# A change to a kernel

A Trainium2 kernel in raw Bass. Each change is traced through the code before it is run; then its result is given, and at the end why.

## The inputs

From the reference program:

~~~python
kernel_name = 'mk_conv_seq_d2_conv_nhwc64_f43b41'
~~~

The reference program's inputs, by name, type and shape:

~~~text
x: float32 [8, 64, 64, 64]
L0_conv_wf: float32 [64, 8]
L0_conv_bf: float32 [8]
L0_conv_wg: float32 [64, 8]
L0_conv_bg: float32 [8]
L0_conv_wh: float32 [64, 64]
L0_conv_bh: float32 [64]
L0_conv_gamma: float32 []
L1_conv_Wq: float32 [64, 64]
L1_conv_bq: float32 [64]
L1_conv_Wk: float32 [64, 64]
L1_conv_bk: float32 [64]
L1_conv_Wv: float32 [64, 64]
L1_conv_bv: float32 [64]
L1_conv_gamma: float32 [1]
~~~

## The kernel

This version passes the check below. Parts that the changes do not touch are left out, as marked.

~~~python
import math
from contextlib import ExitStack
import concourse.bass as bass
from concourse import mybir
F32 = mybir.dt.float32
F16 = mybir.dt.float16
BF16 = mybir.dt.bfloat16
I32 = mybir.dt.int32
ALU = mybir.AluOpType
ACT = mybir.ActivationFunctionType
AX_X = mybir.AxisListType.X
ds = bass.ds
P = 128
BANK = 512
EXPONENT_BITS = 0x7F800000
EXP_UP = 15
LOG_UP = EXP_UP * math.log(2.0)
HALF_TOP = 14
def attention_pair_kernel(nc, x, wf, bf, wg, bg, wh, bh, gamma0, wq, bq, wk, bk, wv, bv, gamma1, out):
    B, H, W, C = x.shape
    N = H * W
    CK = wf.shape[1]
    T = N // P
    C1 = C + 1
    NQ = N // BANK
    CH = 2 * BANK
    NCH = N // CH
    BPC = CH // P
    KS = 9 * CK
    KM = KS + 3
    MROW = 64
    GFW = 2 * CK
    PW = GFW + C
    VW = C + 1
    TR = BANK // P
    RND = T // TR
    RT = T // BPC
    ATN = N // BANK
    ATS = T * ATN
    U0 = 8
    U1 = 2 * NCH
    RING = 4
    LAG0 = 5
    LAG1 = 7
    STEPS0, STEPS1 = NCH * T, T * NCH
    TURN = 8
    HIGH = [{"act": [0, 1, 2, 4, 5, 6], "pool": [3, 7]}, {"act": [0, 1, 4, 5], "pool": [2, 6]}]
    LOW = [{"dve": [0, 2, 4], "pool": [1, 3, 5, 6, 7]}, {"pool": [0, 1, 2, 4, 5, 6]}]
    WHOLE = 3
    DVE_BEHIND = 1
    FREE_ST, FREE_A, FREE_E0, FREE_S1, FREE_E1 = 2, 2, U0, 2, U1
    FREE_LOW = RING
    FREE = 1
    EARLY = U0 // 4
    MROW_AFTER = 2
    TILES = BPC * ATN
    LINED_UP = T // U0 - 1
# ... lines 58 to 61 left out
    with ExitStack() as ctx:
        def sb(name, shape, dt):
            return ctx.enter_context(nc.sbuf_tensor(name, shape, dt))
        def sem(name):
            return ctx.enter_context(nc.semaphore(name))
        score_banks = ctx.enter_context(nc.psum_tensor("score_banks", [P, 4, BANK], F32))
        sum_banks = ctx.enter_context(nc.psum_tensor("sum_banks", [P, 4, BANK], F32))
# ... lines 69 to 115 left out
        v_scaled = sb("v_scaled", [P, 2, NCH, C], F32)
# ... lines 117 to 130 left out
        chunk_w = sb("chunk_w", [P, 2, NCH], F32)
# ... lines 132 to 134 left out
        inv_sum1 = sb("inv_sum1", [P, 2], F32)
        norm_w = sb("norm_w", [P, 2, NCH], F32)
# ... lines 137 to 139 left out
        xt_ps, xt_act, xt_dve = ([sem(f"{n}_{layer}") for layer in range(2)] for n in ("xt_ps", "xt_act", "xt_dve"))
        pj_ps, pj_act, pj_dve = sem("pj_ps"), sem("pj_act"), sem("pj_dve")
# ... lines 142 to 149 left out
        qk_ps, high_done, low_done = sem("qk_ps"), sem("high_done"), sem("low_done")
# ... lines 151 to 154 left out
        high_by = {"act": sem("high_by_act"), "pool": sem("high_by_pool")}
        low_by = {"dve": sem("low_by_dve"), "pool": sem("low_by_pool")}
        v_abs_ready, v_top_ready = ([sem(f"{n}_{layer}") for layer in range(2)] for n in ("v_abs_ready", "v_top_ready"))
        h_scale_ready = sem("h_scale_ready")
        h_scaled_ready, h_high_ready, h_low_ready = sem("h_scaled_ready"), sem("h_high_ready"), sem("h_low_ready")
        v_split_ready = sem("v_split_ready")
        pool_go = sem("pool_go")
        block = ctx.enter_context(nc.Block())
        N_W = 14
        def wait_x_tr(eng, image, layer):
            eng.wait_ge(xt_act[layer], (image + 1) * RT)
            eng.wait_ge(xt_dve[layer], (image + 1) * RT)
        def loads(image, early=False):
            return image + 1 if early else image * 2
        g_cols = g_tr[:, :, :].rearrange("k a n -> k (a n)")
        g_blocks = g_stack[:, :, :, :].rearrange("p a t c -> p (a t) c")
        def place(chunk):
            return chunk % (2 * NCH)
        def half_of_blocks(r, odd):
            return x_tr[0:C, r * CH:(r + 1) * CH].rearrange("c (k a n) -> c k a n", a=2, n=P)[:, :, odd, :]
        def part_done(table, sems, layer, image, t, u):
# ... lines 176 to 180 left out
            return sems[by], image * ((n[0] * STEPS0 + n[1] * STEPS1) // TURN) + before + t * n[layer] + rank
        def wait_high(eng, layer, image, t, u):
            eng.wait_ge(*part_done(HIGH, high_by, layer, image, t, u))
        def wait_low(eng, layer, image, t, u):
            done, count = part_done(LOW, low_by, layer, image, t, u)
            eng.wait_ge(done, count + FREE_LOW)
        def split_high(copy, slot, u):
            return copy(e_high[:, slot, :], probs[:, u % RING, :])
        def split_low(subtract, slot, u):
            return subtract(e_low[:, slot, :], probs[:, u % RING, :], e_high[:, slot, :], ALU.subtract)
        @block.sync
        def _(sp):
            def load(image, first_block):
                sp.dma_start(x_in[:, first_block:first_block + T, :], x_t[image]).then_inc(x_loaded, 16)
            for col, w_, b_ in ((0, wg, bg), (CK, wf, bf), (GFW, wh, bh)):
                n = w_.shape[1]
                sp.dma_start(w0[0:C, col:col + n], w_).then_inc(w_in, 16)
                sp.dma_start(w0[C:C1, col:col + n], b_.unsqueeze(0)).then_inc(w_in, 16)
            load(0, 0)
            for k, w_, b_ in ((0, wq, bq), (1, wk, bk)):
                sp.dma_start(w1[0:C, k, :], w_).then_inc(w_in, 16)
                sp.dma_start(w1[C:C1, k, :], b_.unsqueeze(0)).then_inc(w_in, 16)
            sp.dma_start(w1v[0:C, :], wv).then_inc(w_in, 16)
            sp.dma_start(w1v[C:C1, :], bv.unsqueeze(0)).then_inc(w_in, 16)
            sp.dma_start(gammas[:, 0:1], gamma0.partition_broadcast(P)).then_inc(w_in, 16)
            sp.dma_start(gammas[:, 1:2], gamma1.partition_broadcast(P)).then_inc(w_in, 16)
            sp.wait_ge(xt_ps[0], RT)
            load(1 % B, 0)
            sp.wait_ge(xt_ps[0], 2 * RT)
            load(0, BPC)
            with sp.Fori(0, B) as image:
                ahead, following = (image + 2) % B, (image + 1) % B
                sp.wait_ge(x_mid_ready, image * NCH + NCH - 1 + FREE)
                load(ahead, 0)
                sp.wait_ge(xt_ps[1], (image + 1) * RT)
                load(following, BPC)
                for j in range(NCH):
                    cols = slice(j * CH, (j + 1) * CH)
                    for part, done in ((k_high, high_done), (k_low, low_done)):
                        sp.wait_ge(done, 2 * (image * NQ + (j + 1) * (CH // BANK)))
                        sp.dma_start(part[0:C, cols], part[C:P, cols]).then_inc(k_copied[j], 16)
                for j in range(NCH):
                    sp.wait_ge(y_ready, image * NCH + j + 1 + FREE)
                    sp.dma_start(out_t[image, :, j * BPC:(j + 1) * BPC, :],
                                 x_mid[:, j * BPC:(j + 1) * BPC, :]).then_inc(y_stored, 16)
            sp.wait_ge(x_loaded, (3 + 2 * B) * 16)
            sp.wait_ge(y_stored, 16 * (NCH * B + FREE))
        @block.gpsimd
        def _(pool):
            nc.gpsimd.memset(ident[:], 0.0).then_inc(ident_zero, 1)
            pool.wait_ge(ident_zero, 1)
            nc.gpsimd.affine_select(out=ident[:], in_=ident[:], compare_op=ALU.not_equal, fill=1.0, base=0,
                                    pattern=[[-1, P]], channel_multiplier=1).then_inc(ident_f, 1)
            pool.wait_ge(ident_f, 1)
            nc.gpsimd.tensor_copy(ident_b[:], ident[:]).then_inc(ident_ready, 1)
            nc.gpsimd.memset(g_stack[:], 0.0).then_inc(const_ready, 1)
# ... lines 237 to 254 left out
            def largest_value(image, layer):
                pool.wait_ge(v_abs_ready[layer], image + 1)
                pool.sem_inc(pool_go, 1)
                nc.gpsimd.partition_all_reduce(v_top[:, layer:layer + 1], v_abs[:, layer:layer + 1], P,
                                               bass.bass_isa.ReduceOp.max).then_inc(v_top_ready[layer], 1)
            def split(layer, image, t, u):
# ... lines 261 to 263 left out
                if high:
                    pool.wait_ge(*((exp0_done, step + 1 + FREE_ST) if layer == 0 else (exp1_done, step + 1 + FREE_S1)))
                    pool.wait_ge(pv0_done if layer == 0 else pv1_done, step + 1)
                    pool.sem_inc(pool_go, 1)
                    split_high(lambda o, i: nc.gpsimd.tensor_scalar(o, i, 1.0, 0.0, ALU.mult, ALU.add), u, u
                               ).then_inc(high_by["pool"], 1)
                if low:
                    wait_high(pool, layer, image, t, u)
                    split_low(nc.gpsimd.tensor_tensor, u, u).then_inc(low_by["pool"], 1)
            def steps1(image, t):
                for u in range(U1):
                    split(1, image, t, u)
            def stack_g(image, par):
                for k in range(3):
                    pool.wait_ge(piece_ready, image * 3 + k + 1)
                    dst = g_stack[:, par, :, 3 * CK * k:3 * CK * (k + 1)].rearrange("p t (r c) -> p t r c", r=3)
                    src = piece[k][:, :, 0:CK].unsqueeze(2).to_broadcast([P, T, 3, CK])
                    one = ones_b[:, :].unsqueeze(2).unsqueeze(3).to_broadcast([P, T, 3, CK])
                    nc.gpsimd.tensor_tensor(dst, src, one, ALU.mult).then_inc(g_stacked, 1)
            def low_values(image, par, r):
                blocks = slice(r * BPC, (r + 1) * BPC)
                pool.wait_ge(h_high_ready, image * NCH + r + 1)
                nc.gpsimd.tensor_tensor(h_low[:, par, blocks, :], proj[:, blocks, GFW:PW],
                                        h_high[:, par, blocks, 0:C], ALU.subtract).then_inc(h_low_ready, 1)
# ... lines 288 to 292 left out
            with pool.Fori(0, B) as image:
                def steps0(q, t):
                    for u in range(U0):
                        split(0, image, q * (T // U0) + t, u)
                def residual(q):
                    pool.wait_ge(x_loaded, 16 * (2 * image + 3))
                    pool.wait_ge(y_stored, (image * NCH + FREE) * 16)
                    pool.wait_ge(att0_ready, image * NCH + q + 1 + FREE)
                    nc.gpsimd.tensor_tensor(x_mid[:, ds(q * BPC, BPC), :], att0[:, :, :],
                                            x_in[:, ds(q * BPC + BPC, BPC), :], ALU.add).then_inc(x_mid_ready, 1)
# ... lines 303 to 316 left out
                    low_values(image + 2, par, r)
                with pool.Fori(0, T // 2) as t:
                    steps1(image, t)
        @block.tensor
        def _(pe):
            def transposes(image, layer, src):
                for r in range(RT):
                    if layer == 1:
                        pe.wait_ge(x_mid_ready, image * NCH + r + 1 + FREE)
                    for k in range(BPC // 2):
                        t = r * BPC + 2 * k
                        mm = nc.tensor.transpose(score_banks[:, r, k * P:(k + 1) * P],
                                                 src[:, t:t + 2, :].rearrange("p a c -> p (a c)"), ident[:, :])
                    mm.then_inc(xt_ps[layer], 1)
            def project0(image, early):
                pe.wait_ge(x_loaded, 16 * loads(image, early))
                transposes(image, 0, x_in)
                wait_x_tr(pe, image, 0)
                pe.wait_ge(h_low_ready, image * NCH + FREE)
                for r in range(RND):
                    if r >= 4:
                        pe.wait_ge(pj_act if r % 2 == 0 else pj_dve, image * (RND // 2) + (r - 4) // 2 + 1)
                    for k in range(TR):
                        t = r * TR + k
                        mm = nc.tensor.matmul(score_banks[:, r % 4, k * P:k * P + PW], x_tr[:, t * P:(t + 1) * P],
                                              w0[:, :], start=True, stop=True)
                    mm.then_inc(pj_ps, 1)
                pe.wait_ge(pj_act, (image + 1) * (RND // 2))
                pe.wait_ge(pj_dve, (image + 1) * (RND // 2))
            def transpose_stacks(image, par, rounds=range(NCH)):
                for r in rounds:
                    for src, stacked, used, ready, which in ((f_stack, f_stacked, ft_sb, ft_ps, 0),
                                                             (g_stack, g_stacked, gt_sb, gt_ps, 1)):
                        if r == 0:
                            pe.wait_ge(stacked, (image + 1) * 3)
                        if r >= 2:
                            pe.wait_ge(used, image * NCH + r - 1)
                        bank = sum_banks[0:KM, 2 * (r % 2) + which, :].bitcast(BF16)
                        rows = KM if which == 0 else KS
                        for k in range(BPC):
                            t = r * BPC + k
                            blk = src[:, t, 0:rows] if which == 0 else src[:, par, t, 0:rows]
                            mm = nc.tensor.transpose(bank[0:rows, k * P:(k + 1) * P], blk, ident_b[:, :])
                        mm.then_inc(ready, 1)
            def max_pass_tiles(ahead, blk, js):
                image, par, q = ahead
                for j in js:
                    pe.wait_ge(a_used, image * ATS + q * TILES + blk * ATN + j + 1)
                    nc.tensor.matmul(sum_banks[:, 2 + j % 2, :], g_tr[0:KS, par, ds(q * CH + blk * P, P)],
                                     f_tr[0:KS, par, j * BANK:(j + 1) * BANK], start=True, stop=True).then_inc(a_ready, 1)
            def max_rows(ahead, tiles_ahead):
                image, par, q = ahead
# ... lines 369 to 374 left out
            def scores0(image, par, q, i, u):
                step = image * NCH * T + q * T + i
                pe.wait_ge(exp0_done, step + 1)
                for h in range(2):
                    mm = nc.tensor.matmul(score_banks[:, 2 * (u % 2) + h, :], f_tr[0:KM, par, ds(i * P, P)],
# ... lines 380 to 389 left out
            def open_sums(banks):
                for j in range(banks):
                    nc.tensor.matmul(sum_banks[:, j, :], zeros[:, :],
                                     zeros[:, :].unsqueeze(1).to_broadcast([P, BANK // P, P]), start=True, stop=True,
                                     skip_group_check=True)
            def values0(image, par, q, t, u):
                t, u = t + u // U0, u % U0
                i = t * U0 + u
                wait_low(pe, 0, image, q * (T // U0) + t, u)
                products(u, lambda n: (n // 4, (n % 4) * VW), VW, VW,
                         h_high[:, par, i, :], h_low[:, par, i, :]).then_inc(pv0_done, 1)
            def pair(u):
                return range(2 * (u % 4), 2 * (u % 4) + 2)
            def first_steps0(image, par, q, behind, ahead):
                with pe.Fori(0, 1) as t:
                    first_turn0(image, par, q, behind, ahead, t)
            def first_turn0(image, par, q, behind, ahead, t):
                if behind is None:
                    pe.wait_ge(exp1_done, image * STEPS1 + FREE_S1)
# ... lines 409 to 423 left out
            def other_steps0(image, par, q, ahead, ahead2):
                def steps(t, last):
                    for u in range(U0):
                        late = last and u == MROW_AFTER + 1
                        tiles = (ahead2, u // 4, pair(u)) if last else (ahead, EARLY + t * EARLY + u // 4, pair(u))
                        scores0(image, par, q, t * U0 + u, u)
                        if not late:
                            max_pass_tiles(*tiles)
                        values0(image, par, q, t, u - LAG0)
                        if last and u == MROW_AFTER:
                            max_rows(ahead, 2 * (MROW_AFTER + 1))
                        if late:
                            pe.wait_ge(mrow_sb, image * NCH + q + 2)
                            max_pass_tiles(*tiles)
                with pe.Fori(1, LINED_UP) as t:
                    steps(t, False)
                with pe.Fori(LINED_UP, LINED_UP + 1) as t:
                    steps(t, True)
            def scores1(image, i, k, u):
                pe.wait_ge(exp1_done, image * STEPS1 + k + 1)
                for h in range(2):
                    col = (u % NCH) * CH + h * BANK
                    bank = score_banks[:, 2 * (u % 2) + h, :]
                    nc.tensor.matmul(bank, q_split[:, ds(i * P, P)], k_high[:, col:col + BANK], start=True, stop=False)
                    mm = nc.tensor.matmul(bank, q_split[:, ds(i * P, P)], k_low[:, col:col + BANK],
                                          start=False, stop=True)
                mm.then_inc(s_ready, 1)
# ... lines 451 to 462 left out
                    return
                wait_low(pe, 1, image, t, u)
                products(u, lambda n: (j, n * C), C, C, v_high[:, u // NCH, j, :],
                         v_low[:, u // NCH, j, :]).then_inc(pv1_done, 1)
            pe.wait_ge(ident_ready, 1)
            pe.wait_ge(const_ready, 10)
            pe.wait_ge(w_in, 16 * N_W)
            with pe.Fori(0, 2) as image:
                project0(image, True)
                transpose_stacks(image, image % 2)
                pe.wait_ge(ft_sb, (image + 1) * NCH)
                pe.wait_ge(gt_sb, (image + 1) * NCH)
            for chunk, blocks in ((0, BPC), (1, EARLY)):
                with pe.Fori(0, blocks) as blk:
                    max_pass_tiles((0, 0, chunk), blk, range(ATN))
            max_rows((0, 0, 0), EARLY * ATN)
            with pe.Fori(0, B) as image:
                par, next_par = image % 2, (image + 1) % 2
                first_steps0(image, par, 0, None, (image, par, 1))
                with pe.Fori(0, NCH - 2) as q:
                    other_steps0(image, par, q, (image, par, q + 1), (image, par, q + 2))
                    first_steps0(image, par, q + 1, q, (image, par, q + 2))
                other_steps0(image, par, NCH - 2, (image, par, NCH - 1), (image + 1, next_par, 0))
                first_steps0(image, par, NCH - 1, NCH - 2, (image + 1, next_par, 0))
                other_steps0(image, par, NCH - 1, (image + 1, next_par, 0), (image + 1, next_par, 1))
                for u in range(U0 - LAG0, U0):
                    values0(image, par, NCH - 1, LINED_UP, u)
                pe.wait_ge(exp0_done, (image + 1) * NCH * T + FREE_ST)
                project0(image + 2, False)
                transposes(image, 1, x_mid)
                wait_x_tr(pe, image, 1)
                for r in range(NCH):
                    for k in range(BPC):
                        t = r * BPC + k
                        mm = nc.tensor.matmul(score_banks[:, r, k * C:(k + 1) * C], x_tr[:, t * P:(t + 1) * P],
                                              w1v[:, :], start=True, stop=True)
                    mm.then_inc(v1_ps, 1)
                    if r == NCH - 2:
                        pe.wait_ge(bound_sent, image + 1)
                        nc.tensor.matmul(sum_banks[:, 0, 0:1], bound_in[:, :].to_broadcast([C1, P]), ones[:, :],
                                         start=True, stop=True).then_inc(bound_ps, 1)
                pe.wait_ge(w1s_ready, image + 1)
                pe.wait_ge(mrow_sb, (image + 1) * NCH + 1)
                pe.wait_ge(att0_ready, (image + 1) * NCH + FREE)
                pe.wait_ge(a_used, ((image + 1) * NCH + 1) * TILES + EARLY * ATN + FREE_A)
                for c in range(NQ):
                    if c < 4:
                        pe.wait_ge(v1_sb, image * NCH + c + 1)
                    else:
                        pe.wait_ge(low_done, 2 * (image * NQ + c - 3))
                    nc.tensor.matmul(score_banks[:, c % 4, :], w1s[:, :], x_tr[:, c * BANK:(c + 1) * BANK],
                                     start=True, stop=True).then_inc(qk_ps, 1)
                pe.wait_ge(low_done, 2 * (image + 1) * NQ)
                def steps1(t, first):
                    for u in range(U1):
                        if first and u < NCH:
                            pe.wait_ge(k_copied[u], 32 * (image + 1))
                        scores1(image, t * 2 + u // NCH, t * U1 + u, u)
                        if first and 0 < u <= NCH:
                            transpose_stacks(image + 2, par, [u - 1])
                        if first and u == LAG1:
                            pe.wait_ge(ft_sb, (image + 3) * NCH)
                            pe.wait_ge(gt_sb, (image + 3) * NCH)
                            open_sums(NCH)
                        if not first or u >= LAG1:
                            values1(image, t, u - LAG1)
# ... lines 529 to 534 left out
        def _(act):
            def transposed(image, layer):
                for r in range(RT):
                    act.wait_ge(xt_ps[layer], image * RT + r + 1)
                    nc.scalar.copy(half_of_blocks(r, 0), score_banks[0:C, r, :].rearrange("c (k n) -> c k n", n=P)
                                   ).then_inc(xt_act[layer], 1)
            def max_rows(chunk):
                act.wait_ge(mrow_ps, chunk + 1)
                nc.scalar.copy(g_cols[MROW:KM, ds(place(chunk) * CH, CH)].rearrange("p (a n) -> p a n", a=2),
                               sum_banks[MROW:KM, 2:4, :]).then_inc(mrow_sb, 1)
            def chunk0(image, q):
                def steps(t, last):
                    for u in range(U0):
                        step = image * NCH * T + q * T + t * U0 + u
                        act.wait_ge(st_ready, step + 1)
                        wait_low(act, 0, image, q * (T // U0) + t, u - RING)
                        nc.scalar.activation(probs[:, u % RING, :].rearrange("p (a n) -> p a n", a=2),
                                             score_banks[:, 2 * (u % 2):2 * (u % 2) + 2, :],
                                             ACT.Exp, bias=log_up[:, 0:1]).then_inc(exp0_done, 1)
                        if u in HIGH[0]["act"]:
                            act.wait_ge(exp0_done, step + 1 + FREE_ST)
                            act.wait_ge(pv0_done, step + 1)
                            split_high(nc.scalar.copy, u, u).then_inc(high_by["act"], 1)
                        if last and u == MROW_AFTER:
                            max_rows(image * NCH + q + 1)
                with act.Fori(0, LINED_UP) as t:
                    steps(t, False)
                steps(LINED_UP, True)
            def project0(image):
                transposed(image, 0)
                for r in range(0, RND, 2):
                    act.wait_ge(pj_ps, image * RND + r + 1)
                    nc.scalar.copy(proj[:, r * TR:(r + 1) * TR, 0:PW],
                                   score_banks[:, r % 4, :].rearrange("p (k n) -> p k n", k=TR)[:, :, 0:PW]
                                   ).then_inc(pj_act, 1)
            def stack_f(image):
                for k in range(3):
                    act.wait_ge(piece_ready, image * 3 + k + 1)
                    dst = f_stack[:, :, 0:KS].rearrange("p t (r k c) -> p t r k c", r=3, k=3)[:, :, :, k, :]
                    src = piece[k][:, :, CK:GFW].unsqueeze(2).to_broadcast([P, T, 3, CK])
                    nc.scalar.copy(dst, src).then_inc(f_stacked, 1)
            def transposed_f(image, par, rounds=range(NCH)):
                for r in rounds:
                    act.wait_ge(ft_ps, image * NCH + r + 1)
                    nc.scalar.copy(f_tr[0:KM, par, r * CH:(r + 1) * CH],
                                   sum_banks[0:KM, 2 * (r % 2), :].bitcast(BF16)).then_inc(ft_sb, 1)
            def scale_values(image, r):
                blocks = slice(r * BPC, (r + 1) * BPC)
                act.wait_ge(h_scale_ready, image + 1)
                nc.scalar.activation(proj[:, blocks, GFW:PW], proj[:, blocks, GFW:PW], ACT.Copy,
                                     scale=v_up[:, 0:1]).then_inc(h_scaled_ready, 1)
            def high_values(image, par, r):
                blocks = slice(r * BPC, (r + 1) * BPC)
                act.wait_ge(h_scaled_ready, image * NCH + r + 1)
                nc.scalar.copy(h_high[:, par, blocks, 0:C], proj[:, blocks, GFW:PW]).then_inc(h_high_ready, 1)
# ... lines 590 to 596 left out
                for r in range(NCH):
                    high_values(image, image % 2, r)
            max_rows(0)
            with act.Fori(0, B) as image:
                par = image % 2
                with act.Fori(0, NCH) as q:
                    chunk0(image, q)
                project0(image + 2)
                transposed(image, 1)
                stack_f(image + 2)
                for r in range(NCH):
                    act.wait_ge(v1_ps, image * NCH + r + 1)
                    nc.scalar.copy(v1[:, r * BPC:(r + 1) * BPC, :],
                                   score_banks[:, r, :].rearrange("p (k c) -> p k c", k=BPC)).then_inc(v1_sb, 1)
                for c in range(NQ):
                    act.wait_ge(qk_ps, image * NQ + c + 1)
                    for dst, rows in ((q_split, slice(0, C)), (k_high, slice(C, P))):
                        nc.scalar.copy(dst[rows, c * BANK:(c + 1) * BANK], score_banks[rows, c % 4, :]
                                       ).then_inc(high_done, 1)
                    if c % 2 == 0:
                        scale_values(image + 2, c // 2)
                    else:
                        high_values(image + 2, par, c // 2)
                def steps1(t, first):
                    for u in range(U1):
                        step = image * STEPS1 + t * U1 + u
                        act.wait_ge(bias_ready, step + 1)
                        if u % 4 == WHOLE:
                            act.wait_ge(pv1_done, step + 1)
                            dst = e_whole[:, u // 4, :]
                        else:
                            wait_low(act, 1, image, t, u - RING)
                            dst = probs[:, u % RING, :]
                        nc.scalar.activation(dst.rearrange("p (a n) -> p a n", a=2),
                                             score_banks[:, 2 * (u % 2):2 * (u % 2) + 2, :],
                                             ACT.Exp, bias=exp_bias[:, u:u + 1], scale=down[:, 0:1],
                                             accum_out=part_sum[:, u // NCH, u % NCH:u % NCH + 1]
                                             ).then_inc(exp1_done, 1)
                        if u in HIGH[1]["act"]:
                            act.wait_ge(exp1_done, step + 1 + FREE_S1)
                            act.wait_ge(pv1_done, step + 1)
                            split_high(nc.scalar.copy, u, u).then_inc(high_by["act"], 1)
                        if u % NCH == NCH - 1:
                            par = u // NCH
                            act.wait_ge(below_ready, image * T + t * 2 + par + 1)
                            nc.scalar.activation(chunk_w[:, par, :], below_max[:, par, :], ACT.Exp
                                                 ).then_inc(chunk_w_ready, 1)
                        if first and 0 < u <= NCH:
                            transposed_f(image + 2, image % 2, [u - 1])
                steps1(0, True)
                with act.Fori(1, T // 2) as t:
                    steps1(t, False)
        @block.vector
        def _(dve):
            class Chain:
                base, n = 0, 0
                def link(self, ins):
                    ins.then_inc(dve_step, 1)
                    self.n += 1
                    dve.wait_ge(dve_step, self.base + self.n)
            chain = Chain()
            nc.vector.memset(x_tr[C:C1, :], 1.0).then_inc(const_ready, 1)
            nc.vector.memset(x_abs[C:C1, :], 1.0).then_inc(const_ready, 1)
            dve.wait_ge(w_in, 16 * N_W)
            chain.link(nc.vector.tensor_reduce(w_row[:, :], w1[:, :, :], mybir.AxisListType.XY, ALU.add,
                                               apply_absolute_value=True))
            START = chain.n
            LINK_PIECES, LINK_MAX, LINK_ATT = 6, 4, 2
            LINK_BOUND, LINK_CHUNK, LINK_BELOW, LINK_W = 13, 1, 1, 5
            LINK_BLOCK = NCH * LINK_CHUNK + LINK_BELOW + LINK_W
            L0 = NCH * (LINK_MAX + LINK_ATT)
            BETWEEN = LINK_PIECES + LINK_BOUND
            PER_IMAGE = L0 + BETWEEN + T * LINK_BLOCK
            def transposed(image, layer):
                for r in range(RT):
                    dve.wait_ge(xt_ps[layer], image * RT + r + 1)
                    nc.vector.tensor_copy(half_of_blocks(r, 1), score_banks[C:P, r, :]
                                          .rearrange("c (k n) -> c k n", n=P)).then_inc(xt_dve[layer], 1)
            def block_max(chunk, blk, js):
                for j in js:
                    dve.wait_ge(a_ready, chunk * TILES + blk * ATN + j + 1)
                    nc.vector.reduce_max(tile_max[:, blk, j:j + 1], sum_banks[:, 2 + j % 2, :], AX_X
                                         ).then_inc(a_used, 1)
            def steps0(image, q, t, chunk, first_block, behind=None):
                for u in range(U0):
                    block_max(chunk, first_block + u // 4, range(2 * (u % 4), 2 * (u % 4) + 2))
                    if behind is not None and u == LAG0:
                        attention0(image, image % 2, behind)
                    for half in range(2):
                        if u - DVE_BEHIND - half in LOW[0]["dve"]:
                            low0(image, q * (T // U0) + t, u - DVE_BEHIND - half, half)
            def other_steps0(image, q):
                ahead = image * NCH + q + 1
                with dve.Fori(1, LINED_UP) as t:
                    steps0(image, q, t, ahead, EARLY + t * EARLY)
                split_max(ahead)
                steps0(image, q, LINED_UP, ahead + 1, 0)
            def low0(image, t, u, half):
                if half == 0:
                    wait_high(dve, 0, image, t, u)
                part = slice(half * BANK, (half + 1) * BANK)
                ins = nc.vector.tensor_tensor(e_low[:, u, part], probs[:, u % RING, part], e_high[:, u, part], ALU.subtract)
                if half == 1:
                    ins.then_inc(low_by["dve"], 1)
            def image_scale(image, layer, extra, gam_down):
                col = slice(layer, layer + 1)
                dve.wait_ge(v_top_ready[layer], image + 1)
                chain.link(nc.vector.tensor_scalar(v_top1[:, col], v_top[:, col], 2.0 ** -100, None, ALU.max))
                chain.link(nc.vector.tensor_scalar(v_pow2[:, col].bitcast(I32), v_top1[:, col].bitcast(I32),
                                                   EXPONENT_BITS, None, ALU.bitwise_and))
# ... lines 707 to 712 left out
                else:
                    chain.link(up_)
            def split_max(chunk):
                dve.wait_ge(a_used, (chunk + 1) * TILES + FREE_A)
                blocks = ds(place(chunk) * BPC, BPC)
                chain.link(nc.vector.reduce_max(row_max0[:, :], tile_max[:, :, :], AX_X))
# ... lines 719 to 724 left out
            def attention0(image, par, q):
                dve.wait_ge(pv0_done, image * NCH * T + (q + 1) * T + FREE_E0)
                dve.wait_ge(x_mid_ready, image * NCH + q + FREE)
                sums = sum_banks[:, 0:2, 0:4 * VW].rearrange("p a (k c) -> p a k c", c=VW)
                chain.link(nc.vector.reciprocal(inv_sum0[:, :, :], sums[:, :, :, C]))
                chain.link(nc.vector.tensor_scalar(inv_gam0[:, :, :], inv_sum0[:, :, :], gam_down0[:, ds(par, 1)], None, ALU.mult))
                nc.vector.tensor_tensor(att0[:, :, :].rearrange("p (a k) c -> p a k c", a=2), sums[:, :, :, 0:C],
                                        inv_gam0[:, :, :].unsqueeze(3).to_broadcast([P, 2, BPC // 2, C]),
                                        ALU.mult).then_inc(att0_ready, 1)
            def rebase(value):
                chain.base, chain.n = value, 0
            def project0(image):
                transposed(image, 0)
                for r in range(1, RND, 2):
                    dve.wait_ge(pj_ps, image * RND + r + 1)
                    nc.vector.tensor_copy(proj[:, r * TR:(r + 1) * TR, 0:PW],
                                          score_banks[:, r % 4, :].rearrange("p (k n) -> p k n", k=TR)[:, :, 0:PW]
                                          ).then_inc(pj_dve, 1)
            def pieces(image):
                dve.wait_ge(pj_dve, (image + 1) * (RND // 2))
                dve.wait_ge(pj_act, (image + 1) * (RND // 2))
                src = proj[:, :, 0:GFW]
                for k in range(3):
                    nc.vector.tensor_copy(piece[k][:, :, :], src).then_inc(piece_ready, 1)
                    if k < 2:
                        dve.wait_ge(piece_ready, image * 3 + k + 1)
                        chain.link(nc.vector.tensor_tensor(src, src, piece[k][:, :, :], ALU.subtract))
            def largest_h():
                nc.vector.tensor_reduce(v_abs[:, 0:1], proj[:, :, GFW:PW], mybir.AxisListType.XY, ALU.max,
                                        apply_absolute_value=True).then_inc(v_abs_ready[0], 1)
            def transposed_g(image, par, rounds=range(NCH)):
                for r in rounds:
                    dve.wait_ge(gt_ps, image * NCH + r + 1)
                    nc.vector.tensor_copy(g_tr[0:KS, par, r * CH:(r + 1) * CH],
                                          sum_banks[0:KS, 2 * (r % 2) + 1, :].bitcast(BF16)).then_inc(gt_sb, 1)
# ... lines 760 to 769 left out
            with dve.Fori(0, BPC) as blk:
                block_max(0, blk, range(ATN))
            split_max(0)
            with dve.Fori(0, EARLY) as blk:
                block_max(1, blk, range(ATN))
            START += 2 * LINK_PIECES + LINK_MAX
            with dve.Fori(0, B) as image:
                start = image * PER_IMAGE + START
                par = image % 2
                steps0(image, 0, 0, image * NCH + 1, EARLY)
                with dve.Fori(0, NCH - 1) as q:
                    rebase(start + q * (LINK_MAX + LINK_ATT))
                    other_steps0(image, q)
                    steps0(image, q + 1, 0, image * NCH + q + 2, EARLY, q)
                    assert chain.n == LINK_MAX + LINK_ATT
                rebase(start + L0 - LINK_MAX - LINK_ATT)
                other_steps0(image, NCH - 1)
                attention0(image, par, NCH - 1)
                rebase(start + L0)
                project0(image + 2)
                pieces(image + 2)
                transposed(image, 1)
                wait_x_tr(dve, image, 1)
                chain.link(nc.vector.tensor_reduce(x_abs[0:C, :], x_tr[0:C, :], AX_X, ALU.max, apply_absolute_value=True))
                nc.vector.tensor_tensor(bound_in[:, :], x_abs[:, :], w_row[:, :], ALU.mult).then_inc(bound_sent, 1)
                dve.wait_ge(bound_ps, image + 1)
                chain.link(nc.vector.tensor_scalar(bound[:, :], sum_banks[:, 0, 0:1], 2.0 ** -100, None, ALU.max))
                chain.link(nc.vector.tensor_scalar(pow2[:, :].bitcast(I32), bound[:, :].bitcast(I32), EXPONENT_BITS,
                                                   None, ALU.bitwise_and))
                chain.link(nc.vector.reciprocal(inv_pow2[:, :], pow2[:, :]))
                chain.link(nc.vector.tensor_scalar(up[:, :], inv_pow2[:, :], 2.0 ** HALF_TOP, None, ALU.mult))
                chain.link(nc.vector.tensor_scalar(down1[:, :], pow2[:, :], 2.0 ** -HALF_TOP, None, ALU.mult))
                chain.link(nc.vector.tensor_tensor(down[:, :], down1[:, :], down1[:, :], ALU.mult))
                chain.link(nc.vector.tensor_scalar(neg_down[:, :], down[:, :], -1.0, None, ALU.mult))
                nc.vector.tensor_scalar(w1s[:, :], w1[:, :, :].rearrange("p a c -> p (a c)"), up[0:C1, 0:1], None,
# ... lines 805 to 807 left out
                nc.vector.tensor_reduce(v_abs[:, 1:2], v1[:, :, :], mybir.AxisListType.XY, ALU.max,
                                        apply_absolute_value=True).then_inc(v_abs_ready[1], 1)
                image_scale(image + 2, 0, 0, gam_down0[:, ds(par, 1)])
                for c in range(NQ):
                    dve.wait_ge(high_done, 2 * (image * NQ + c + 1))
                    cols = slice(c * BANK, (c + 1) * BANK)
                    nc.vector.tensor_tensor(q_split[C:P, cols], score_banks[0:C, c % 4, :], q_split[0:C, cols],
                                            ALU.subtract).then_inc(low_done, 1)
                    nc.vector.tensor_tensor(k_low[C:P, cols], score_banks[C:P, c % 4, :], k_high[C:P, cols],
                                            ALU.subtract).then_inc(low_done, 1)
                image_scale(image, 1, -EXP_UP, gam_down1[:, :])
                assert chain.n == BETWEEN
                def weigh_chunks(i, par):
                    dve.wait_ge(chunk_w_ready, image * T + i + 1)
                    dve.wait_ge(exp1_done, image * STEPS1 + (i + 1) * NCH + FREE_S1)
                    chain.link(nc.vector.tensor_tensor_reduce(
                        out=part_scr[:, :], in0=part_sum[:, par, :], in1=chunk_w[:, par, :], scale=1.0, scalar=0.0,
                        op0=ALU.mult, op1=ALU.add, accum_out=row_sum1[:, par:par + 1]))
                    chain.link(nc.vector.reciprocal(inv_sum1[:, par:par + 1], row_sum1[:, par:par + 1]))
                    chain.link(nc.vector.tensor_scalar(norm_w[:, par, :], chunk_w[:, par, :], inv_sum1[:, par:par + 1],
                                                       v_up[:, 1:2], ALU.mult, ALU.mult))
                def weigh_values(i, par):
                    dve.wait_ge(pv1_done, image * NCH * T + i * NCH + FREE_E1 - NCH)
                    chain.link(nc.vector.tensor_tensor(v_scaled[:, par, :, :],
                                                       v1[:, i, :].unsqueeze(1).to_broadcast([P, NCH, C]),
                                                       norm_w[:, par, :].unsqueeze(2).to_broadcast([P, NCH, C]), ALU.mult))
                def split_values(par):
                    chain.link(nc.vector.tensor_copy(v_high[:, par, :, :], v_scaled[:, par, :, :]))
                    nc.vector.tensor_tensor(v_low[:, par, :, :], v_scaled[:, par, :, :], v_high[:, par, :, :],
                                            ALU.subtract).then_inc(v_split_ready, 1)
                def steps1(t, first):
                    for u in range(U1):
                        k = image * NCH * T + t * U1 + u
                        par, j = u // NCH, u % NCH
                        dve.wait_ge(s_ready, k + 1)
                        chain.link(nc.vector.reduce_max(chunk_max[:, par, j:j + 1],
                                                        score_banks[:, 2 * (u % 2):2 * (u % 2) + 2, :]
                                                        .rearrange("p a n -> p (a n)"), AX_X))
                        nc.vector.tensor_scalar(exp_bias[:, u:u + 1], chunk_max[:, par, j:j + 1], neg_down[:, 0:1],
                                                LOG_UP, ALU.mult, ALU.add).then_inc(bias_ready, 1)
                        if j == NCH - 1:
                            chain.link(nc.vector.reduce_max(row_max1[:, par:par + 1], chunk_max[:, par, :], AX_X))
                            nc.vector.tensor_scalar(below_max[:, par, :], chunk_max[:, par, :],
                                                    row_max1[:, par:par + 1], down[:, 0:1], ALU.subtract, ALU.mult
                                                    ).then_inc(below_ready, 1)
                        if first and 0 < u <= NCH:
                            transposed_g(image + 2, image % 2, [u - 1])
                        if not (first and par == 0):
                            if j == 0:
                                weigh_chunks(t * 2 + par - 1, 1 - par)
                            elif j == 1:
                                weigh_values(t * 2 + par - 1, 1 - par)
                            elif j == 2:
                                split_values(1 - par)
                main = start + L0 + BETWEEN
                rebase(main)
                steps1(0, True)
                with dve.Fori(1, T // 2) as t:
                    rebase(main + t * (2 * LINK_BLOCK) - LINK_W)
                    steps1(t, False)
                    assert chain.n == 2 * LINK_BLOCK
                rebase(start + PER_IMAGE - LINK_W)
                weigh_chunks(T - 1, 1)
                weigh_values(T - 1, 1)
                split_values(1)
                dve.wait_ge(pv1_done, (image + 1) * NCH * T + FREE_E1)
                for j in range(NCH):
                    blocks = slice(j * BPC, (j + 1) * BPC)
                    nc.vector.scalar_tensor_tensor(
                        out=x_mid[:, blocks, :].rearrange("p k c -> p (k c)"), in0=sum_banks[:, j, :],
                        scalar=gam_down1[:, :], in1=x_mid[:, blocks, :].rearrange("p k c -> p (k c)"),
                        op0=ALU.mult, op1=ALU.add).then_inc(y_ready, 1)
_INS = ['x', 'L0_conv_wf', 'L0_conv_bf', 'L0_conv_wg', 'L0_conv_bg', 'L0_conv_wh', 'L0_conv_bh', 'L0_conv_gamma',
        'L1_conv_Wq', 'L1_conv_bq', 'L1_conv_Wk', 'L1_conv_bk', 'L1_conv_Wv', 'L1_conv_bv', 'L1_conv_gamma']
def kernel(**inputs):
# ... lines 883 to 888 left out
    for name in _INS:
        a = _np.ascontiguousarray(inputs[name])
        arrays[f"in_{name}_dram"] = a
        args.append(nc.dram_tensor(f"in_{name}_dram", a.shape, _mybir.dt.from_np(a.dtype), kind="ExternalInput").ap())
    shape = tuple(inputs['x'].shape)
    args.append(nc.dram_tensor("out_0_dram", shape, _mybir.dt.float32, kind="ExternalOutput").ap())
# ... lines 895 to 898 left out
~~~

## The check

Each version is built for the chip and then run in the instruction-level simulator with its race detector on. The run must end, and the outputs must be finite and agree with the reference within bounds. A version can fail by a data race, a semaphore race, a deadlock, NaN or inf, wrong values, a read of memory that it has not written, or a refusal by the build. The simulator fills memory that was never written with NaN and refuses most reads of bytes that still belong to an earlier tile.

## Change 1, to the kernel above

~~~diff
--- before.py
+++ after.py
@@ -44,8 +44,8 @@
     LAG1 = 7
     STEPS0, STEPS1 = NCH * T, T * NCH
     TURN = 8
-    HIGH = [{"act": [0, 1, 2, 4, 5, 6], "pool": [3, 7]}, {"act": [0, 1, 4, 5], "pool": [2, 6]}]
-    LOW = [{"dve": [0, 2, 4], "pool": [1, 3, 5, 6, 7]}, {"pool": [0, 1, 2, 4, 5, 6]}]
+    HIGH = [{"act": [0, 1, 2, 4, 5, 6], "pool": [3, 7]}, {"act": [0, 2, 4, 6], "pool": [1, 5]}]
+    LOW = [{"dve": [0, 2, 6], "pool": [1, 3, 4, 5, 7]}, {"pool": [0, 1, 2, 4, 5, 6]}]
     WHOLE = 3
     DVE_BEHIND = 1
     FREE_ST, FREE_A, FREE_E0, FREE_S1, FREE_E1 = 2, 2, U0, 2, U1
@@ -161,9 +161,9 @@
         pool_go = sem("pool_go")
         block = ctx.enter_context(nc.Block())
         N_W = 14
-        def wait_x_tr(eng, image, layer):
-            eng.wait_ge(xt_act[layer], (image + 1) * RT)
-            eng.wait_ge(xt_dve[layer], (image + 1) * RT)
+        def wait_x_tr(eng, image, layer, r=RT - 1):
+            eng.wait_ge(xt_act[layer], image * RT + r + 1)
+            eng.wait_ge(xt_dve[layer], image * RT + r + 1)
         def loads(image, early=False):
             return image + 1 if early else image * 2
         g_cols = g_tr[:, :, :].rearrange("k a n -> k (a n)")
@@ -323,6 +323,7 @@
                 for r in range(RT):
                     if layer == 1:
                         pe.wait_ge(x_mid_ready, image * NCH + r + 1 + FREE)
+                        pe.wait_ge(pj_act if r % 2 == 0 else pj_dve, (image + 2) * (RND // 2) + (RND - 4 + r) // 2 + 1)
                     for k in range(BPC // 2):
                         t = r * BPC + 2 * k
                         mm = nc.tensor.transpose(score_banks[:, r, k * P:(k + 1) * P],
@@ -331,9 +332,10 @@
             def project0(image, early):
                 pe.wait_ge(x_loaded, 16 * loads(image, early))
                 transposes(image, 0, x_in)
-                wait_x_tr(pe, image, 0)
                 pe.wait_ge(h_low_ready, image * NCH + FREE)
                 for r in range(RND):
+                    if r * TR % BPC == 0:
+                        wait_x_tr(pe, image, 0, r * TR // BPC)
                     if r >= 4:
                         pe.wait_ge(pj_act if r % 2 == 0 else pj_dve, image * (RND // 2) + (r - 4) // 2 + 1)
                     for k in range(TR):
@@ -341,8 +343,6 @@
                         mm = nc.tensor.matmul(score_banks[:, r % 4, k * P:k * P + PW], x_tr[:, t * P:(t + 1) * P],
                                               w0[:, :], start=True, stop=True)
                     mm.then_inc(pj_ps, 1)
-                pe.wait_ge(pj_act, (image + 1) * (RND // 2))
-                pe.wait_ge(pj_dve, (image + 1) * (RND // 2))
             def transpose_stacks(image, par, rounds=range(NCH)):
                 for r in rounds:
                     for src, stacked, used, ready, which in ((f_stack, f_stacked, ft_sb, ft_ps, 0),
@@ -469,6 +469,8 @@
             pe.wait_ge(w_in, 16 * N_W)
             with pe.Fori(0, 2) as image:
                 project0(image, True)
+                pe.wait_ge(pj_act, (image + 1) * (RND // 2))
+                pe.wait_ge(pj_dve, (image + 1) * (RND // 2))
                 transpose_stacks(image, image % 2)
                 pe.wait_ge(ft_sb, (image + 1) * NCH)
                 pe.wait_ge(gt_sb, (image + 1) * NCH)
@@ -490,8 +492,8 @@
                 pe.wait_ge(exp0_done, (image + 1) * NCH * T + FREE_ST)
                 project0(image + 2, False)
                 transposes(image, 1, x_mid)
-                wait_x_tr(pe, image, 1)
                 for r in range(NCH):
+                    wait_x_tr(pe, image, 1, r)
                     for k in range(BPC):
                         t = r * BPC + k
                         mm = nc.tensor.matmul(score_banks[:, r, k * C:(k + 1) * C], x_tr[:, t * P:(t + 1) * P],
@@ -512,9 +514,10 @@
                         pe.wait_ge(low_done, 2 * (image * NQ + c - 3))
                     nc.tensor.matmul(score_banks[:, c % 4, :], w1s[:, :], x_tr[:, c * BANK:(c + 1) * BANK],
                                      start=True, stop=True).then_inc(qk_ps, 1)
-                pe.wait_ge(low_done, 2 * (image + 1) * NQ)
                 def steps1(t, first):
                     for u in range(U1):
+                        if first and u < 2:
+                            pe.wait_ge(low_done, 2 * ((image + 1) * NQ - 2 + 2 * u))
                         if first and u < NCH:
                             pe.wait_ge(k_copied[u], 32 * (image + 1))
                         scores1(image, t * 2 + u // NCH, t * U1 + u, u)
@@ -603,11 +606,12 @@
                     chunk0(image, q)
                 project0(image + 2)
                 transposed(image, 1)
-                stack_f(image + 2)
                 for r in range(NCH):
                     act.wait_ge(v1_ps, image * NCH + r + 1)
                     nc.scalar.copy(v1[:, r * BPC:(r + 1) * BPC, :],
                                    score_banks[:, r, :].rearrange("p (k c) -> p k c", k=BPC)).then_inc(v1_sb, 1)
+                    if r == NCH - 2:
+                        stack_f(image + 2)
                 for c in range(NQ):
                     act.wait_ge(qk_ps, image * NQ + c + 1)
                     for dst, rows in ((q_split, slice(0, C)), (k_high, slice(C, P))):
@@ -650,9 +654,13 @@
         def _(dve):
             class Chain:
                 base, n = 0, 0
-                def link(self, ins):
+                def count(self, ins):
                     ins.then_inc(dve_step, 1)
                     self.n += 1
+                def link(self, ins):
+                    self.count(ins)
+                    self.wait()
+                def wait(self):
                     dve.wait_ge(dve_step, self.base + self.n)
             chain = Chain()
             nc.vector.memset(x_tr[C:C1, :], 1.0).then_inc(const_ready, 1)
@@ -677,14 +685,21 @@
                     dve.wait_ge(a_ready, chunk * TILES + blk * ATN + j + 1)
                     nc.vector.reduce_max(tile_max[:, blk, j:j + 1], sum_banks[:, 2 + j % 2, :], AX_X
                                          ).then_inc(a_used, 1)
-            def steps0(image, q, t, chunk, first_block, behind=None):
+            def steps0(image, q, t, chunk, first_block, behind=None, start=False):
                 for u in range(U0):
                     block_max(chunk, first_block + u // 4, range(2 * (u % 4), 2 * (u % 4) + 2))
                     if behind is not None and u == LAG0:
                         attention0(image, image % 2, behind)
                     for half in range(2):
-                        if u - DVE_BEHIND - half in LOW[0]["dve"]:
-                            low0(image, q * (T // U0) + t, u - DVE_BEHIND - half, half)
+                        step = u - DVE_BEHIND - half
+                        if step % U0 in LOW[0]["dve"] and not (start and step < 0):
+                            low0(image, q * (T // U0) + t, step, half)
+            def last_lows0(image):
+                for u in range(U0, U0 + DVE_BEHIND + 1):
+                    for half in range(2):
+                        step = u - DVE_BEHIND - half
+                        if step < U0 and step in LOW[0]["dve"]:
+                            low0(image, NCH * (T // U0) - 1, step, half)
             def other_steps0(image, q):
                 ahead = image * NCH + q + 1
                 with dve.Fori(1, LINED_UP) as t:
@@ -694,6 +709,7 @@
             def low0(image, t, u, half):
                 if half == 0:
                     wait_high(dve, 0, image, t, u)
+                u = u % U0
                 part = slice(half * BANK, (half + 1) * BANK)
                 ins = nc.vector.tensor_tensor(e_low[:, u, part], probs[:, u % RING, part], e_high[:, u, part], ALU.subtract)
                 if half == 1:
@@ -776,7 +792,7 @@
             with dve.Fori(0, B) as image:
                 start = image * PER_IMAGE + START
                 par = image % 2
-                steps0(image, 0, 0, image * NCH + 1, EARLY)
+                steps0(image, 0, 0, image * NCH + 1, EARLY, start=True)
                 with dve.Fori(0, NCH - 1) as q:
                     rebase(start + q * (LINK_MAX + LINK_ATT))
                     other_steps0(image, q)
@@ -784,14 +800,15 @@
                     assert chain.n == LINK_MAX + LINK_ATT
                 rebase(start + L0 - LINK_MAX - LINK_ATT)
                 other_steps0(image, NCH - 1)
+                last_lows0(image)
                 attention0(image, par, NCH - 1)
                 rebase(start + L0)
                 project0(image + 2)
-                pieces(image + 2)
                 transposed(image, 1)
                 wait_x_tr(dve, image, 1)
                 chain.link(nc.vector.tensor_reduce(x_abs[0:C, :], x_tr[0:C, :], AX_X, ALU.max, apply_absolute_value=True))
                 nc.vector.tensor_tensor(bound_in[:, :], x_abs[:, :], w_row[:, :], ALU.mult).then_inc(bound_sent, 1)
+                pieces(image + 2)
                 dve.wait_ge(bound_ps, image + 1)
                 chain.link(nc.vector.tensor_scalar(bound[:, :], sum_banks[:, 0, 0:1], 2.0 ** -100, None, ALU.max))
                 chain.link(nc.vector.tensor_scalar(pow2[:, :].bitcast(I32), bound[:, :].bitcast(I32), EXPONENT_BITS,
@@ -824,11 +841,11 @@
                         out=part_scr[:, :], in0=part_sum[:, par, :], in1=chunk_w[:, par, :], scale=1.0, scalar=0.0,
                         op0=ALU.mult, op1=ALU.add, accum_out=row_sum1[:, par:par + 1]))
                     chain.link(nc.vector.reciprocal(inv_sum1[:, par:par + 1], row_sum1[:, par:par + 1]))
-                    chain.link(nc.vector.tensor_scalar(norm_w[:, par, :], chunk_w[:, par, :], inv_sum1[:, par:par + 1],
+                    chain.count(nc.vector.tensor_scalar(norm_w[:, par, :], chunk_w[:, par, :], inv_sum1[:, par:par + 1],
                                                        v_up[:, 1:2], ALU.mult, ALU.mult))
                 def weigh_values(i, par):
                     dve.wait_ge(pv1_done, image * NCH * T + i * NCH + FREE_E1 - NCH)
-                    chain.link(nc.vector.tensor_tensor(v_scaled[:, par, :, :],
+                    chain.count(nc.vector.tensor_tensor(v_scaled[:, par, :, :],
                                                        v1[:, i, :].unsqueeze(1).to_broadcast([P, NCH, C]),
                                                        norm_w[:, par, :].unsqueeze(2).to_broadcast([P, NCH, C]), ALU.mult))
                 def split_values(par):
@@ -868,7 +885,9 @@
                     assert chain.n == 2 * LINK_BLOCK
                 rebase(start + PER_IMAGE - LINK_W)
                 weigh_chunks(T - 1, 1)
+                chain.wait()
                 weigh_values(T - 1, 1)
+                chain.wait()
                 split_values(1)
                 dve.wait_ge(pv1_done, (image + 1) * NCH * T + FREE_E1)
                 for j in range(NCH):
~~~

### Trace

**Step 1. Hunks in order.**
1. `HIGH[1]` and `LOW[0]` lists: which engine splits which step; `e_high`, `e_low`, `high_by`, `low_by`.
2. `wait_x_tr` gets a round `r`: `xt_act`, `xt_dve`.
3. `transposes` for layer 1 gets a `pj_act`/`pj_dve` wait: `score_banks`.
4. `project0` on PE: one full `wait_x_tr` becomes one per chunk; the closing `pj_*` waits go.
5. The early loop gets those `pj_*` waits back.
6. The v1 matmuls wait per chunk.
7. `low_done` wait moves into `steps1`, in two parts.
8. ACT `stack_f` moves behind v1 copy 2.
9. `Chain` is split into `count`, `link`, `wait`.
10. DVE `steps0`, `last_lows0`, `low0`: lows may cross a turn.
11. DVE `pieces` moves behind `bound_sent`.
12. `norm_w` and `v_scaled` are counted without an immediate wait; the tail gets `chain.wait()`.

**Step 2. Sizes.** Two blocks of x fill 128 transpose columns, so C=64. The pass tile index `EARLY + t * EARLY + u // 4` must end at BPC-1=7 with t=LINED_UP-1, and EARLY=2 gives LINED_UP=3, so T=32, N=4096. Hence NCH=RT=4, BPC=8, TR=4, RND=8, NQ=8, PW=80.

**Step 3. Lists (hunks 1, 10).** Layer 0 low steps are {0,2,6} on DVE and {1,3,4,5,7} on Pool: eight in all, none twice. Layer 1 high steps are {0,2,4,6} and {1,5}; 3 and 7 are whole. With DVE_BEHIND=1, step 6 half 0 runs at u=7, and half 1 at the next turn's u=0, where step=-2 and -2 % 8 = 6. `low0` reduces u to 6 and increments once there. The first turn of an image skips it by `start and step < 0`; after the last turn `last_lows0` at u=8 gives half 1, step 6. Every low step is done once. Can the late half stall? PE's values for step 6 come at the next turn's u=3, and ACT needs it at u=2 (u-RING=-2); DVE reaches it after the u=0 tiles, which PE issues before either. `attention0` comes after `last_lows0`. `part_done` and part of `split_max` are left out, so their arithmetic is not checked here.

**Step 4. Layer 1 transposes (hunk 3).** Round r rewrites bank r, last used by project rounds 4+r. The count above `(image + 2) * 4` is 3,3,4,4 for r=0..3: ACT's third copy reads round 4, DVE's third reads round 5, the fourth copies read rounds 6 and 7. Each bank is free. x_tr chunk r was read by earlier matmuls, which complete in program order according to the Trainium skill (the TensorE page), and the copy that overwrites it waits on `xt_ps[1]`. Ordered.

**Step 5. PE `project0` (hunk 4).** The transposes write `score_banks[:, r, k * P:(k + 1) * P]`, k=0..3: round r fills all 512 columns of bank r, r=0..3. Readers are ACT, `score_banks[0:C, r, :]`, then `xt_act`; and DVE, `score_banks[C:P, r, :]`, then `xt_dve`.
Now the matmuls by hand, image 0 of the early loop:
- r=0: 0*4%8=0, wait_x_tr(0): both counts >= 1. Writes bank 0, whose reads are done; reads x_tr blocks 0..3 of chunk 0, ready.
- r=1: 4%8=4, no x_tr wait, and `r >= 4` is false. Reads blocks 4..7 of chunk 0, ready. Writes `score_banks[:, 1, k*128 : k*128+80]`.
Question: who has proved that bank 1's transposed data was read out? That is the second copy of each engine, counts 2. PE holds counts of only 1.

**Step 6. Other orders that could cover bank 1.** `h_low_ready >= image * NCH + FREE` concerns an earlier image's values and stands before the loop; at image 0 it asks only for the initial FREE. `x_loaded` is the input DMA. ACT's and DVE's order on `xt_ps` runs from PE to them, not back. ACT's chunk 1 copy follows its chunk 0 copy, so the increment to 1 says nothing of it. PE needs just four matmuls of 80 columns before round 1, while the copy of chunk 1 has 512 columns to read. Nothing orders them. The old code closed it with `wait_x_tr(pe, image, 0)` at 4 of each before any matmul.

**Step 7. Same loop, later trips.** r=2 waits for chunk 1 (counts 2) yet writes bank 2, which needs counts 3. r=3 adds no wait and writes bank 3, needing 4. r=4 waits for chunk 2; bank 0 is guarded by `pj_act`. r=5..7 rewrite banks behind `pj_*` counts, fine. Three of the first four rounds are exposed, in every call. The bytes overlap: columns 128k..128k+79, partitions 0..127, against both engines' full-width reads. The PSUM page of the skill also calls such a matmul write beside another engine's read in one bank and quadrant a collision.

**Step 8. Hunks 5, 6.** The early loop's stacks start after both pj counts. v1 matmul r writes bank r and waits for chunk r: here bank and chunk index agree, unlike `project0`.

**Step 9. Hunk 7.** u=0 waits for 2*(8·image+6): c=0..5 done, so banks 0 and 1 (c=4,5) are read; scores use banks 0,1 and columns 0..1023. u=1 waits for all 16, before banks 2,3. `k_copied` remains. Closed.

**Step 10. Hunks 8, 11.** DVE sends `bound_sent`, runs `pieces`, then waits `bound_ps`. PE's bound matmul needs only `bound_sent`; ACT's `stack_f` needs `piece_ready`, which awaits nothing from ACT beyond finished `pj_act`. No cycle. ACT scales proj only later, behind `h_scale_ready`.

**Step 11. Hunks 9, 12.** `norm_w` is counted at j=0; the j=1 `reduce_max` link waits on the cumulative count before `weigh_values` reads it. `v_scaled` is counted at j=1 and covered by the link at j=2 before `split_values`. The tail has explicit waits. LINK totals are unchanged.

**Step 12. Weighing.** Everything but hunk 4 holds in the printed lines. The unordered pair in `project0`, PE writing bank 1 against ACT and DVE reading it, is met in the first early image, on every schedule as a missing order. Wrong values could follow but the race detector should report first. Forecast: a data race on `score_banks`.

Verdict before the run: it fails with a data race (chance of passing: 4 in 100).

### Result

The version failed with a data race.

~~~text
PsumBankConflict: PSUM bank conflict (core 0): DVE READ(score_banks) and the earlier PE WRITE(score_banks) both use PSUM bank 1, partitions 64-95, and nothing orders them: the earlier instruction is PE instruction #22 and engine DVE is only synchronized with PE instructions through #8.
Prior Instruction I-830 :  PE Matmult out=[dt.float32@score_banks_set+640:[[2048, 128], [1, 80]]] in=[dt.float32@w0_set:[[80, 65], [1, 80]], dt.float32@x_tr_set+640:[[4096, 65], [1, 128]]] start_tensor_calc=True stop_tensor_calc=True tile_size=(128, 128) tile_position=(0, 0) 
Current Instruction I-9596 : DVE TensorCopy wait:S[xt_ps_0]>=R[DVE_tmp_9593] out=[dt.float32@x_tr_set+1152:[[4096, 64], [256, 4], [1, 128]]] in=[dt.float32@score_banks_set+131584:[[2048, 64], [1, 512]]]  update:S[xt_dve_0]++1
~~~

## Trying a fix

Step 5 found it: PE #22 is the round 1 matmul with k=1 (640 = 512 + 128), writing bank 1. The DVE copy at 131584 (64*2048 + 512) reads it, synchronized only through #8, the last transpose of round 1. Round r must wait for copy r.

~~~diff
--- before.py
+++ after.py
@@ -335,6 +335,6 @@
                 pe.wait_ge(h_low_ready, image * NCH + FREE)
                 for r in range(RND):
-                    if r * TR % BPC == 0:
-                        wait_x_tr(pe, image, 0, r * TR // BPC)
+                    if r < RT:
+                        wait_x_tr(pe, image, 0, r)
                     if r >= 4:
                         pe.wait_ge(pj_act if r % 2 == 0 else pj_dve, image * (RND // 2) + (r - 4) // 2 + 1)
~~~

Rounds 0 to 3 now wait for counts 1 to 4 of both engines, so bank r is read out before it is rewritten; chunk r // 2 is ready by then, and rounds 4 to 7 find all four chunks. The copies depend only on the transposes issued earlier, so no cycle arises. The remaining risk is a second fault in the crossed-turn lows, the moved waits or the left-out lines; the printed counts hold. Chance of passing: 87 in 100.

The patched version passed the check.

The pass confirms the bank order in the simulator; the patched version was not run on a chip. The patch cures the fault without surplus order and gives up the overlap of rounds 1 to 3 with the copies of their banks. "counts 1 to 4" holds for image 0; later images add `image * RT`. "depend only on the transposes" is too narrow: each copy also follows its engine's earlier instructions. No other hunk was tested alone.

## Why change 1 failed

The rule comes from the message and the PSUM page of the Trainium skill: accesses by two engines to one bank and quadrant must be ordered. Before the change, `wait_x_tr(pe, image, 0)` ahead of the loop held back every matmul until both engines had copied out all four banks. A chip could be harmed too, because the matmul can overwrite transposed x not yet copied or raise `PSUM_COLLISION`; this was not run.

The trace in hindsight. Step 5 decided it; steps 6 and 7 excluded other orders and extended it to rounds 2 and 3. Step 10 misstates one wait: `pieces` now stands behind `wait_x_tr(dve, image, 1)`, so `piece_ready` also awaits ACT's layer 1 copies, not only `pj_act`. ACT issues those copies in `transposed(image, 1)` before `stack_f`, so the conclusion that there is no cycle still holds. Step 3 leans on unseen lines: `first_turn0` for the order of the tiles before the carried-over half, and `part_done` for the counts. Step 10's claim about `h_scale_ready` rests on the left-out part of `image_scale`. The patched version keeps the new lists, the lows carried over a turn, the moved waits, `pieces`, `stack_f` and the chain change. Its pass settles for the simulator, for all of them together, the doubts of steps 3, 4 and 8 to 11.

To carry over. When one full wait before a loop is split into waits per round, derive each round's count from both the data it reads and the memory it overwrites, in PSUM by the bank, since here two rounds share a chunk but not a bank.
